# A change to a kernel

A Trainium2 kernel in raw Bass. Each change is traced through the code before it is run; then its result is given, and at the end why.

## The inputs

From the reference program:

~~~python
kernel_name = 'mk_gnn_preln_d4_gnn_r16_af5de2'
~~~

The reference program's inputs, by name, type and shape:

~~~text
x: float32 [3125, 512]
src: int32 [53125]
dst: int32 [53125]
edge_weight: float32 [53125]
L0_gnn_W: float32 [512, 512]
L1_gnn_W: float32 [512, 512]
L1_gnn_b: float32 [512]
L2_gnn_W1: float32 [512, 512]
L2_gnn_b1: float32 [512]
L2_gnn_W2: float32 [512, 512]
L2_gnn_b2: float32 [512]
L3_gnn_Ws: float32 [8, 512, 64]
L3_gnn_Wb: float32 [8, 64]
L3_gnn_a_w: float32 [8, 128]
L3_gnn_a_b: float32 [8]
~~~

## The kernel

This version passes the check below. Parts that the changes do not touch are left out, as marked.

~~~python
import numpy as np
import concourse.bass as bass
from concourse import mybir
from contextlib import ExitStack
F32 = mybir.dt.float32
I32 = mybir.dt.int32
F32R = mybir.dt.float32r
BF16 = mybir.dt.bfloat16
F16 = mybir.dt.float16
ALU = mybir.AluOpType
ACT = mybir.ActivationFunctionType
AX = mybir.AxisListType
# ... lines 13 to 15 left out
    def mark(self, instruction):
        instruction.then_inc(self.sem, 1)
        self.n += 1
def build(nc, x_in, src_in, dst_in, w_in, W0_in, W1_in, b1_in, G1_in, g1_in, G2_in, g2_in,
          Ws_in, Wb_in, aw_in, ab_in, out):
    N, D = x_in.shape
    E = src_in.shape[0]
    H, _, DP = Ws_in.shape
    TN = 125
    TILES = N // TN
# ... lines 26 to 44 stand in the diff
    JOINT = 3
    LAST = 1
# ... lines 47 to 53 stand in the diff
    KB = D // 128
    EC = 4
    EP = CHUNKS // EC
    EROW = EC * CE
    RING = 11
    SELS = 12
    SB = 4
    SGROUPS = STEPS // SB
# ... lines 62 to 82 left out
    BLOCKS = 7
    BLOCK_ENDS = [TILES * (b + 1) // BLOCKS for b in range(BLOCKS)]
    LAGS = ((8, "turned"), (10, "first"), (12, "turned_y"), (14, "second"), (18, "turned_h"), (20, "scores"), (23, "rows"))
    SCORES_FROM = (13, 23, 34)
    SLOPE = 0.2
# ... lines 88 to 94 stand in the diff
    TURNED_AT = 27
    Z_AT, Z_OUT = 59, 67
    DEN_AT, DEN_W = 448, 24
    FIX = RS // 2
    FIXES = STEPS // FIX
# ... lines 100 to 114 left out
    SIGNALS = ALONE + (STEPS - ALONE) // SB
# ... lines 116 to 119 left out
    assert STEPS % SB == 0 and SELS % SB == 0 and ALONE % SB == 0 and ALONE >= TILES + SB - 1
    assert RING > SB + NAGG and SELS >= 2 * SB and DEG_END + 3 * TILES < STEPS
    assert RING >= 7 + KB and STEPS % LOADED_TILES == 0
    assert KB * D == 2 * H * CE and NG * UG == STEPS and STEPS % TC == 0 and TC * 3 * H <= 512
    assert 4 * RS <= DEN_AT <= 512 - DEN_W and DEN_W == 3 * H and XB <= FIX and FIX * H <= 512 and TN % 2 == 1
    assert TN <= PLACES_W and PLACES_W + 2 * XB * H <= 512
    assert all((FIX * n - FIX_ON) <= FIX * n // XB * XB for n in range(1, FIXES)) and FIX_IN < FIX
    assert RS % 2 == 0 and SK <= 128 and 2 * CTH <= 512 and SPL % 16 == 0 and CT % CA == 0
    assert TILES * TN == N and RB * RS == STEPS and EP * EC == CHUNKS and KB * 128 == D and H * DP == D
    ctx = ExitStack()
    with ctx:
        def sb(name, shape, dt=F32):
            return ctx.enter_context(nc.sbuf_tensor(name, shape, dt))
        def signal(name):
            return ctx.enter_context(nc.semaphore(name))
        V, A, P, G, S = nc.vector, nc.scalar, nc.tensor, nc.gpsimd, nc.sync
        edge_rows = nc.dram_tensor("edge_rows", (CHUNKS, 3 * CE), I32, kind="Internal").ap()
        table = [nc.dram_tensor(f"table{n}", (N, D), F32, kind="Internal").ap() for n in range(2)]
        counts_dram = nc.dram_tensor("edge_counts", (N, TILES * TN), F16, kind="Internal").ap()
        h2_dram = nc.dram_tensor("h2_halves", (N, 2 * D), F16, kind="Internal").ap()
# ... lines 140 to 146 left out
        big = sb("big", [128, 5632])
        stage = sb("stage", [128, 5 * D])
        sel_room = sb("sel", [CE, SLOT_W])
# ... lines 150 to 154 left out
        ident = sb("ident", [128, 128])
        node_iota = sb("node_iota", [128, TN])
        ones = sb("ones", [128, 128])
        eps = sb("eps", [128, 1])
        src_t = sb("src_t", [CE, STEPS], I32)
        dl_t = sb("dl_t", [CE, STEPS])
        w_t = sb("w_t", [CE, STEPS])
        tile_row = sb("tile_row", [1, STEPS], I32)
        end_row = sb("end_row", [1, -(-TILES // LOADED) * LOADED], I32)
        past = sb("past", [1, TILES], I32)
        alone_end = sb("alone_end", [1, TILES], I32)
        tid_row = sb("tid_row", [1, -(-TILES // LOADED) * LOADED], I32)
        thr_i = sb("thr_i", [128, TILES - 1], I32)
# ... lines 168 to 171 left out
        den_room = sb("den", [128, TILES * DEN_W])
# ... lines 173 to 184 left out
        score_room = sb("node_scores", [128, 2 * TILES * H])
        u_all, t_all = (score_room[0:TN, n * TILES * H:(n + 1) * TILES * H].rearrange("p (t h) -> p t h", h=H) for n in range(2))
# ... lines 187 to 194 left out
        iota_i = stage[:, 0:TN].bitcast(I32)
        gstep_i = sb("gstep_i", [BRS, BRB], I32)
        gstep_f = sb("gstep_f", [BRS, BRB])
        gnumber = sb("gnumber", [BRS, BRB])
        group_no = sb("group_no", [BRS, BRB])
        gchunk = sb("gchunk", [BRS, BRB], I32)
        gbase = sb("gbase", [BRS, BRB])
        step_i = sb("step_i", [RS, RB], I32)
        step_f = sb("step_f", [RS, RB])
        place_i = sb("place_i", [128, 1], I32)
        tile_i = sb("tile_i", [128, TILES - 1], I32)
# ... lines 206 to 210 left out
        gstep = sb("gstep", [RS, RB], I32)
        zero = sb("zero", [RS, CE])
        flags_room = sb("flags8", [128, 2 * STEPS])
        flags8 = flags_room[0:H, :].rearrange("p (a i) -> p a i", a=2)
        spare = sb("spare", [128, 6, D])
        banks = ctx.enter_context(nc.psum_tensor("banks", [128, 8, 512], F32))
        bank = [banks[:, n, :] for n in range(8)]
        tiles, upper = banks[:, 0:NAGG, :], banks[:, 4:4 + NAGG, :]
# ... lines 219 to 222 left out
        flat_spare = spare[:, :, :].rearrange("p a b -> p (a b)")
        flat_stage = stage[:, :]
        def hbuf(n):
            return stage[0:TN, n % 2 * D:(n % 2 + 1) * D]
        def zbuf(n):
            return stage[0:TN, (2 + n % 3) * D:(3 + n % 3) * D]
        raw_w = big[:, 4 * FW:4 * FW + KB * D].rearrange("p (k d) -> p k d", k=KB)
        raw_w0 = flat_ring[:, 7 * D:11 * D].rearrange("p (k d) -> p k d", k=KB)
# ... lines 231 to 237 stand in the diff
            return slot16[n % SLOTS][0:TN, s * TN:(s + 1) * TN]
        HOT_W = KEY_W // 2 + (TN + 1) // 2
        key_hot = [flat_spare[:, n * HOT_W:n * HOT_W + KEY_W // 2].bitcast(F16) for n in range(HOTS)]
        low_hot = [flat_spare[:, n * HOT_W + KEY_W // 2:(n + 1) * HOT_W].bitcast(F16)[:, 0:TN] for n in range(HOTS)]
# ... lines 242 to 271 stand in the diff
        T2 = TILES * TILES
        first = flat_acc[:, 0:TILES + 1]
        count, chunk0, key, rank, pos_count, pos_chunk0, pos_end, pos_first = (
            flat_acc[:, (2 + n) * 32:(2 + n) * 32 + TILES] for n in range(8))
        shift, move = (flat_acc[:, (10 + n) * 32:(10 + n) * 32 + TILES] for n in range(2))
        before, after = (flat_acc[:, (12 + n) * 32:(12 + n) * 32 + TILES + 1] for n in range(2))
# ... lines 278 to 282 left out
        ed = flat_ring[0:EP, 0:3 * D].bitcast(I32).rearrange("p (c a e) -> p c a e", c=EC, a=3)
        edf = flat_ring[0:EP, 0:3 * D].rearrange("p (c a e) -> p c a e", c=EC, a=3)
        dst_f = den_room[0:EP, 0:EROW]
        dst_junk = flat_ring[0:EP, 4 * D:5 * D]
        step_rows = [flat_ring[0:RS, (3 + b) * D:(3 + b) * D + 3 * CE] for b in range(RB)]
        rsf = big[0:RS, 0:RB * 2 * CE].rearrange("p (b a e) -> p b a e", b=RB, a=2)
        dst_rows = big[0:RS, RB * 2 * CE:RB * 2 * CE + RB * CE // 2].bitcast(BF16).rearrange("p (b e) -> p b e", b=RB)
        hot = big[:, 0:TILES * STEPS // 2].bitcast(BF16).rearrange("p (t i) -> p t i", t=TILES)
        s_hi, s_lo, srcm = (stage[:, n * STEPS:(n + 1) * STEPS] for n in range(3))
        lo_hot = stage[:, 3 * STEPS:3 * STEPS + 2 * SB * 64].bitcast(BF16).rearrange("p (q n) -> p q n", n=128)
        src_rows = [big[0:RS, 5 * FW // 2 + n * FW // 2:3 * FW + n * FW // 2].bitcast(BF16).rearrange("p (b e) -> p b e", b=RB) for n in range(3)]
        src_p, src_r, src_int = (big[0:RS, (8 + n) * FW:(9 + n) * FW].rearrange("p (b e) -> p b e", b=RB) for n in range(3))
        keep, nlast, pf, pb_ = (big[0:RS, n * FW:(n + 1) * FW].rearrange("p (b e) -> p b e", b=RB) for n in range(4))
        row8 = big[0:H, 4 * FW:4 * FW + 4 * (STEPS + 2)].rearrange("p (a i) -> p a i", a=4)
# ... lines 297 to 299 left out
        w3 = [big[:, 8 * FW:8 * FW + D], big[:, 8 * FW + D:8 * FW + 2 * D], stage[:, 3 * D:4 * D], stage[:, 4 * D:5 * D]]
        raw_wh = big[:, 4 * FW:4 * FW + KB * D].rearrange("p (k h j) -> p k h j", k=KB, h=H)
        aw_bc = big[:, 8 * FW:8 * FW + 2 * D].rearrange("p (s h j) -> p s h j", s=2, h=H)
        prod = stage[:, 0:D].rearrange("p (h j) -> p h j", h=H)
        wb_bc = big[:, 10 * FW:10 * FW + D]
# ... lines 305 to 313 left out
        ue = big[:, 4 * FW:4 * FW + STEPS * H].rearrange("p (i h) -> p i h", h=H)
# ... lines 315 to 332 left out
        inner16 = big[0:RS, 0:FW].bitcast(BF16).rearrange("p (b e c) -> p b e c", b=RB, c=2)[:, :, :, 1]
        ident16 = ident[:, :].bitcast(BF16).rearrange("p (e c) -> p e c", c=2)[:, :, 1]
        less_ident = zero[0:RS, 0:RS]
        fixes = [stage[0:RS, n * FIX * H:(n + 1) * FIX * H].rearrange("p (j h) -> p j h", h=H) for n in range(2)]
        PARTS = stage[:, 2 * D:2 * D + 2 * XB * DEN_W]
        parts4 = PARTS.rearrange("p (q i s h) -> p q i s h", q=2, s=3, h=H)
        parts4_hi = PARTS.bitcast(BF16).rearrange("p (q i c b) -> p q i c b", q=2, i=XB, b=2)[:, :, :, :, 1]
        exps_hi = big[:, 4 * FW:4 * FW + STEPS * H].bitcast(BF16).rearrange("p (i h b) -> p i h b", h=H, b=2)[:, :, :, 1]
        places16 = flat_sel[:, 0:SELS * TN].bitcast(BF16).rearrange("p (s c b) -> p s c b", s=SELS, b=2)[:, :, :, 1]
        den_p = upper[0:TN, :, DEN_AT:DEN_AT + DEN_W]
# ... lines 343 to 345 left out
        zeros = ident[0:1, 1:TN + 1]
        wide = b2_bc[0:1, :]
# ... lines 348 to 356 left out
            return acc[:, t, 0:KB * TN].rearrange("p (k n) -> p k n", k=KB) if t >= TILES - LATE // 2 else late_rows[t % 2]
        def rows_made(t):
            return acc[0:TN, t, :] if t >= TILES - LATE else rows3_out[t % 2]
        def count_bank(k):
            return bank[(5, 0, 1, 2)[k % 4]]
# ... lines 362 to 368 stand in the diff
        pads = signal("pads")
        rows_loaded = [signal(f"rows_loaded{q}") for q in range(5)]
        x_first = signal("x_first")
        w0_in = signal("w0_in")
# ... lines 373 to 430 left out
        scanned, ex_turned, alpha_ok = signal("scanned"), signal("ex_turned"), signal("alpha_ok")
        cor_in, cor_ok = signal("cor_in"), signal("cor_ok")
        den_open = signal("den_open")
        fix_in, fix_mm, fixed, parts_ok = signal("fix_in"), signal("fix_mm"), signal("fixed"), signal("parts_ok")
# ... lines 435 to 441 stand in the diff
        dense_ok = signal("dense_ok")
        z_free = signal("z_free")
        h2_ok = signal("h2_ok")
        fin_v = signal("fin_v")
        out_st = signal("out_st")
        full = E // EROW
        rest = E - full * EROW
# ... lines 449 to 453 left out
        def step_value(n):
            layer, i = divmod(n, STEPS)
            return SIGNALS * layer + (i + 1 if i < ALONE else ALONE + (i - ALONE) // SB + 1)
# ... lines 457 to 460 left out
        assert all(i <= ACC0 + j for j, i in enumerate(IN_ACC))
# ... lines 462 to 466 left out
        assert len(early_group) == len(early) == TILES + 14 and len(early_groups) == len(got_early)
# ... lines 468 to 472 left out
        X_FIRST, X_AGAIN, H2_IN = 32, 32 + 32 * XQ, 32 + 32 * XQ + 32 * HQ
# ... lines 474 to 477 left out
        def sel_value(layer, i):
            return i + 1 if layer == 0 else STEPS + (layer - 1) * SGROUPS + i // SB + 1
# ... lines 480 to 492 left out
        def vector_program():
# ... lines 494 to 522 left out
            def iota_row(layer):
                V.tensor_copy(iota_p, node_iota[:, :]).then_inc(iota_in, 1)
                V.wait_ge(iota_in, layer + 1)
            def hot_rows(layer, i):
# ... lines 527 to 529 left out
                V.wait_ge(stepped, step_value(n + SB - 1 - SELS))
                to = sel[:, n % SELS:n % SELS + SB, :]
                V.tensor_tensor(to, iota_p[:, None, :].to_broadcast([CE, SB, TN]),
                                dl_t[:, i:i + SB, None].to_broadcast([CE, SB, TN]), ALU.is_equal).then_inc(sel_ok, 1)
# ... lines 534 to 536 left out
            V.tensor_copy(node_iota[:, :], iota_i[:, :]).then_inc(consts, 1)
            V.tensor_copy(step_f[:, :], step_i[:, :]).then_inc(consts, 1)
            V.tensor_copy(tile_f[:, :], tile_i[:, :]).then_inc(consts, 1)
            V.tensor_copy(place[:, 0:1], place_i[:, :]).then_inc(consts, 1)
            V.memset(ones[:, :], 1.0).then_inc(consts, 1)
            V.memset(eps[:, :], EPS).then_inc(consts, 1)
            V.wait_ge(consts, 6)
            own.mark(V.tensor_scalar(out=less_place[:, :], in0=place[:, :], scalar1=-1.0, scalar2=None, op0=ALU.mult))
            for to, at, less in ((digit, SPL, SPL), (low_digit, SA, 1)):
                own.mark(V.tensor_scalar(out=to[:, :], in0=place[:, :], scalar1=float(at), scalar2=float(less), op0=ALU.is_ge, op1=ALU.mult))
            for to, of in ((hot_bias, CENTRE + 1), (hot_scale, 2)):
                own.mark(V.tensor_scalar(out=to[:, :], in0=place[:, :], scalar1=float(TN), scalar2=float(of), op0=ALU.is_ge, op1=ALU.mult))
            V.wait_ge(v_own, own.n)
            own.mark(V.tensor_tensor(less_place[:, :], less_place[:, :], hot_bias[:, :], ALU.add))
            V.wait_ge(v_own, own.n)
            own.mark(V.tensor_scalar(out=hot_bias[:, :], in0=hot_bias[:, :], scalar1=-1.0, scalar2=1.0, op0=ALU.mult, op1=ALU.add))
            own.mark(V.tensor_scalar(out=hot_scale[:, :], in0=hot_scale[:, :], scalar1=-1.0, scalar2=None, op0=ALU.add))
            own.mark(V.tensor_tensor(digit[:, :], place[:, :], digit[:, :], ALU.subtract))
            V.wait_ge(v_own, own.n)
# ... lines 556 to 563 stand in the diff
                V.wait_ge(consts, 8)
                for t in range(1, TILES):
                    if t > 1:
                        V.wait_ge(counted, t - 1)
                    V.tensor_scalar(out=dst_junk, in0=dst_f, scalar1=float(t * TN), scalar2=None, op0=ALU.is_lt,
# ... lines 569 to 576 left out
                def changes(to, of, room):
                    own.mark(V.memset(room[:, 0:1], 0.0))
                    own.mark(V.tensor_copy(room[:, 1:TILES + 1], of))
                    V.wait_ge(v_own, own.n)
                    own.mark(V.tensor_tensor(to, room[:, 1:TILES + 1], room[:, 0:TILES], ALU.subtract))
# ... lines 582 to 586 left out
                number = node_iota[:, 0:TILES]
# ... lines 588 to 590 left out
                own.mark(V.memset(first[:, TILES:TILES + 1], float(STEPS)))
# ... lines 592 to 612 left out
                own.mark(V.tensor_tensor(at_place, rank[:, None, :].to_broadcast([128, TILES, TILES]),
                                         number[:, :, None].to_broadcast([128, TILES, TILES]), ALU.is_equal))
# ... lines 615 to 717 left out
            def degrees():
# ... lines 719 to 743 left out
                for t in range(TILES):
                    yield
                    V.tensor_scalar(out=hot[:, t, :], in0=s_hi, scalar1=tid[:, t:t + 1], scalar2=None,
                                    op0=ALU.is_equal).then_inc(deg_hot, 1)
            def place_hots(g):
# ... lines 749 to 753 left out
                V.tensor_tensor(lo_hot[:, i % (2 * SB):i % (2 * SB) + SB, 0:TN], iota_p[:, None, :].to_broadcast([CE, SB, TN]),
                                s_lo[:, i:i + SB, None].to_broadcast([CE, SB, TN]), ALU.is_equal).then_inc(deg_place, 1)
# ... lines 756 to 817 left out
            def group_tables():
# ... lines 819 to 822 left out
                V.tensor_scalar(out=first_i[:, 0:GROUPS - 1], in0=bank[7][:, 0:GROUPS - 1], scalar1=-0.5,
                                scalar2=0.5 * EP * EROW, op0=ALU.mult, op1=ALU.add).then_inc(below, 1)
# ... lines 825 to 832 left out
                own.mark(V.tensor_tensor(place_of_tile, tid[:, :, None].to_broadcast([128, TILES, TILES]),
                                         node_iota[:, None, 0:TILES].to_broadcast([128, TILES, TILES]), ALU.is_equal))
                V.wait_ge(v_own, own.n)
                own.mark(V.tensor_scalar(out=steps_n, in0=steps_n, scalar1=1.0, scalar2=None, op0=ALU.add))
                V.wait_ge(v_own, own.n)
                yield
                yield from permuted(chunk_p, first_n[:, 0:GROUPS])
                yield from permuted(steps_p, steps_n)
                own.mark(V.tensor_tensor_scan(end_p, ones[:, 0:1].to_broadcast([128, GROUPS]), steps_p, 0.0, ALU.mult, ALU.add))
                own.mark(V.tensor_scalar(out=base_p.rearrange("p (t q) -> p t q", q=GT), in0=tid[:, :, None].to_broadcast([128, TILES, GT]),
                                         scalar1=float(TN), scalar2=None, op0=ALU.mult))
                V.wait_ge(v_own, own.n)
                yield
                own.mark(V.tensor_tensor(first_p, end_p, steps_p, ALU.subtract))
                own.mark(V.scalar_tensor_tensor(out=base_p.rearrange("p (t q) -> p t q", q=GT), in0=node_iota[:, None, 0:GT].to_broadcast([128, TILES, GT]),
                                                scalar=float(GW_N), in1=base_p.rearrange("p (t q) -> p t q", q=GT), op0=ALU.mult, op1=ALU.add))
                V.tensor_copy(group_end[:, 0:GROUPS], end_p[0:1, :]).then_inc(group_steps, 1)
                V.wait_ge(v_own, own.n)
                own.mark(V.tensor_tensor(shift_p, chunk_p, first_p, ALU.subtract))
                yield
                own.mark(V.tensor_tensor(begun_g, gstep_f[:, :, None].to_broadcast([BRS, BRB, GROUPS]),
                                         first_p[0:BRS, None, :].to_broadcast([BRS, BRB, GROUPS]), ALU.is_ge))
# ... lines 855 to 860 left out
                yield from steps_between(gbase[:, :], base_p, GROUPS)
                yield from steps_between(gnumber[:, :], shift_p, GROUPS)
# ... lines 863 to 865 left out
            def edge_keys():
                source, target, spare_row = (rows3[:, :, a, :] for a in range(3))
                whole = spare_row.bitcast(I32)
                V.wait_ge(rows_in, 16 * (RB + BRB))
                own.mark(V.tensor_scalar(out=whole, in0=source.bitcast(I32), scalar1=4195.0, scalar2=None, op0=ALU.mult))
# ... lines 871 to 878 left out
                own.mark(V.scalar_tensor_tensor(out=source, in0=spare_row, scalar=-float(TN), in1=source.bitcast(I32), op0=ALU.mult, op1=ALU.add))
                yield
                own.mark(V.tensor_tensor(target, target.bitcast(I32), gbase[:, :, None].to_broadcast([BRS, BRB, CE]), ALU.subtract))
# ... lines 882 to 886 left out
                own.mark(V.scalar_tensor_tensor(out=key_extra, in0=target, scalar=float(GW_N), in1=key_extra, op0=ALU.is_ge, op1=ALU.add))
# ... lines 888 to 892 left out
                V.scalar_tensor_tensor(out=spare_row, in0=spare_row, scalar=float(GW_N), in1=key_extra, op0=ALU.mult, op1=ALU.add).then_inc(keys_ok, 1)
                yield
                own.mark(V.memset(key_names, -1.0))
                V.wait_ge(keys_ok, 1)
                own.mark(V.tensor_copy(low_names, node_iota[:, :]))
                own.mark(V.tensor_scalar(out=prior[:, 0:TILES], in0=tid[:, :], scalar1=float(GW_N), scalar2=None, op0=ALU.mult))
                V.wait_ge(v_own, own.n)
                yield
                own.mark(V.tensor_tensor(key_names[:, 0:TILES * GW_N].rearrange("p (t r) -> p t r", r=GW_N),
                                         prior[:, 0:TILES, None].to_broadcast([128, TILES, GW_N]),
                                         node_iota[:, None, 0:GW_N].to_broadcast([128, TILES, GW_N]), ALU.add))
                yield
            def take_keys(b):
                V.wait_ge(keys_turned, b + 1)
                own.mark(V.tensor_copy(key_t[:, b * BRS:(b + 1) * BRS], bank[3][:, 128:128 + BRS]))
                own.mark(V.tensor_copy(group_row[:, b * BRS:(b + 1) * BRS], bank[3][0:1, 384:384 + BRS]))
                V.tensor_copy(low_t[:, b * BRS:(b + 1) * BRS], bank[3][:, 256:256 + BRS]).then_inc(keys_ok, 1)
# ... lines 910 to 916 stand in the diff
                V.tensor_scalar(out=dis[:, TILES:TILES + 1], in0=bank[6][0:TN, 0:1], scalar1=squares[0:TN, 1:2], scalar2=1e-20, op0=ALU.add,
                                op1=ALU.max).then_inc(square_ok, 1)
            def root_of_degrees():
                n = TILES + 1
# ... lines 921 to 974 left out
            for i in range(STEPS):
                if i >= SELS:
                    V.wait_ge(stepped, step_value(i - SELS))
                V.tensor_scalar(out=sel[:, i % SELS, :], in0=node_iota[:, :], scalar1=dl_t[:, i:i + 1],
                                scalar2=w_t[:, i:i + 1], op0=ALU.is_equal, op1=ALU.mult).then_inc(sel_ok, 1)
# ... lines 980 to 1032 left out
            def segment_flags():
# ... lines 1034 to 1048 left out
                V.tensor_tensor(row8[:, 2, 1:STEPS + 1], row8[:, 0, 1:STEPS + 1], row8[:, 1, 1:STEPS + 1],
                                ALU.is_equal).then_inc(fl_edge, 1)
# ... lines 1051 to 1225 left out
            def src_hot(k):
# ... lines 1227 to 1229 left out
                V.tensor_scalar(out=sp_hot[k % 3][0:SK], in0=sp[k % NB][0:SK], scalar1=digit[0:SK, 0:1], scalar2=None,
                                op0=ALU.is_equal).then_inc(sp_ok, 1)
# ... lines 1232 to 1260 left out
            def target_sum(c):
                V.wait_ge(te_mm, (c + 1) * TC // SB)
# ... lines 1263 to 1415 left out
        def scalar_program():
# ... lines 1417 to 1421 left out
            def ln_relu(g, t, to):
                q = g % 4
                A.wait_ge(ln_bias, g + 1)
                A.activation(to, x[0:TN, t, :], ACT.Relu, bias=rstd[:, q, 1:2], scale=rstd[:, q, 0:1]).then_inc(ln_h, 1)
            def split_high(raw):
                for k in range(KB):
                    A.wait_ge(w0_in if k < KB // 2 else w_in_sb, 16)
                    A.copy(wh[:, k, :], raw[:, k, :]).then_inc(w_hi, 1)
            def rows_high(g, relu=False):
# ... lines 1431 to 1433 left out
                A.activation(hTh[:, g % 2, :, :].rearrange("p k n -> p (k n)"), turned_bank(g)[:, 0:KB * TN],
                             ACT.Relu if relu else ACT.Copy).then_inc(pj_hi, 1)
            def set_bank(n, layer, t):
                if layer == LAST:
                    own.mark(A.activation(den_p[:, n, :], ident[0:TN, 0:DEN_W], ACT.Copy, scale=0.0))
                    A.wait_ge(a_own, own.n)
                A.activation(bank[n][0:TN, :], ident[0:TN, 0:1].to_broadcast([TN, D]), ACT.Copy, scale=0.0).then_inc(fresh, 1)
            end_regs = [A.alloc_register(f"end{n}") for n in range(LOADED)]
            def keep_tiles(layer):
                for t in range(TILES):
                    n = (t + layer) % NAGG
                    if t % LOADED == 0:
                        A.reg_load(end_regs, end_row[0:1, t:t + LOADED])
                    end = nc.s_assert_within(A.snap(end_regs[t % LOADED]) & 511, 1, SIGNALS,
# ... lines 1448 to 1451 left out
                    else:
                        own.mark(A.copy(den[:, t, :], den_p[:, n, :]))
                        A.wait_ge(a_own, own.n)
                        A.copy(acc[0:TN, t, :], bank[n][0:TN, :]).then_inc(kept, 1)
# ... lines 1456 to 1458 left out
                    if layer == 0:
                        count_groups(COUNTS_FIRST + COUNTS_EACH * t, COUNTS_FIRST + COUNTS_EACH * (t + 1))
            def count_groups(first_g, end_g):
                for g in range(first_g, min(end_g, GROUPS - 1)):
                    if g >= 2:
                        A.wait_ge(group_counted, g - 1)
                    A.activation(count_junk[g % 2], dst_f, ACT.Sign, bias=group_bias[0:EP, g:g + 1],
                                 accum_out=group_counts[:, g:g + 1]).then_inc(group_counted, 1)
            def take_groups():
                A.wait_ge(group_steps, 1)
                for n in range(GROUPS):
                    t, q = divmod(n, GT)
                    if q == 0:
                        A.reg_load(end_regs[0:GT], group_end[0:1, n:n + GT])
                        if t >= MAKES:
                            wait_stored(A, COUNTS_N + t - MAKES)
# ... lines 1475 to 1486 stand in the diff
                    A.wait_ge(x_new, TILES + k - 1)
                A.activation(sums[k % 2], count_bank(k)[0:TN, :], ACT.Relu, scale=dis_out[:, k:k + 1]).then_inc(kept, 1)
            def keep_second_sums(k):
                A.wait_ge(dense_ok, TILES + k + 1)
# ... lines 1491 to 1494 left out
                A.activation(sums[k % 2], sum_bank(k)[0:TN, :], ACT.Copy, scale=1.0 / ROW_SCALE).then_inc(kept, 1)
# ... lines 1496 to 1500 left out
            A.wait_ge(consts, 6)
            for n in range(TILES + 5):
# ... lines 1503 to 1517 left out
                if 0 <= t < TILES:
# ... lines 1519 to 1521 left out
                    A.copy(zbuf(t), bank[6 + t % 2][0:TN, :]).then_inc(pj_out, 1)
# ... lines 1523 to 1525 left out
            for k in range(KB):
                A.wait_ge(w_turned, k + 1)
                A.copy(wh[:, k, :], bank[4 + k]).then_inc(w_hi, 1)
# ... lines 1529 to 1531 left out
            A.wait_ge(consts, 8)
            count_groups(0, COUNTS_FIRST)
# ... lines 1534 to 1540 left out
            def dst_hot(k):
# ... lines 1542 to 1544 left out
                if k >= 3:
                    A.wait_ge(te_mm, (k - 2) * UG // SB)
                A.activation(dp_hot[k % 3][0:TN + 1], dp[k % NB][0:TN + 1], ACT.Relu, bias=hot_bias[0:TN + 1, :],
                             scale=hot_scale[0:TN + 1, :]).then_inc(dp_ok, 1)
            def repeat(b, back):
                A.copy(repeated(b, back).rearrange("p (h e) -> p h e", e=CE),
# ... lines 1551 to 1555 left out
            def edge_scores(b, half):
# ... lines 1557 to 1561 left out
                A.copy(zr[:, b, h0:h0 + 4, :].rearrange("p h e -> p (h e)"), bank[6 + half][0:RS, :]).then_inc(sc_z, 1)
# ... lines 1563 to 1592 left out
        def tensor_program():
# ... lines 1594 to 1608 left out
            tile_regs = [P.alloc_register(f"tile{n}") for n in range(LOADED_TILES)]
# ... lines 1610 to 1640 left out
            P.wait_ge(consts, 6)
            for n in range(TILES + 5):
# ... lines 1643 to 1658 left out
                if n == TURNED_AT:
                    P.wait_ge(rows_ready, 1)
                    for b in range(RB):
                        for a in range(3):
                            piece = step_rows[b][:, 2 * CE:3 * CE] if a == 2 else rsf[:, b, a, :]
                            P.transpose(bank[a][:, b * RS:(b + 1) * RS], piece, ident[0:RS, 0:RS])
                        last = P.transpose(bank[3][0:1, b * RS:(b + 1) * RS], tstep[:, b:b + 1], ident[0:RS, 0:RS])
                    last.then_inc(rows_turned, 1)
            def degree_group(g, q):
                P.wait_ge(deg_place, g + 1)
                for e in range(SB):
                    last = P.matmul(degrees_at(), lo_hot[:, q * SB + e, 0:TN], hot[:, :, g * SB + e],
                                    start=False, stop=True, skip_group_check=True)
                last.then_inc(deg_sum, 1)
            def open_banks():
                for n in range(NAGG):
                    P.matmul(bank[n][0:TN, :], zeros, wide, start=True, stop=True).then_inc(opened, 1)
# ... lines 1676 to 1678 left out
            for k in range(KB):
# ... lines 1680 to 1683 left out
                for m in range(KB):
                    last = P.transpose(bank[4 + k][:, m * 128:(m + 1) * 128], raw_w[:, m, k * 128:(k + 1) * 128], ident[:, :])
                last.then_inc(w_turned, 1)
            def turn_key_rows(b):
                P.wait_ge(keys_ok, b + 1)
                P.transpose(bank[3][:, 128:128 + BRS], rows3[:, b, 2, :], ident[0:BRS, 0:BRS])
                P.transpose(bank[3][:, 256:256 + BRS], rows3[:, b, 0, :], ident[0:BRS, 0:BRS])
                P.transpose(bank[3][0:1, 384:384 + BRS], group_no[:, b:b + 1], ident[0:BRS, 0:BRS]).then_inc(keys_turned, 1)
            groups = 0
            for i in range(STEPS):
# ... lines 1694 to 1698 left out
                if i == SUM_AT:
                    P.wait_ge(group_counted, GROUPS - 1)
                    P.wait_ge(pj_out, TILES + SUM_TILE - 1)
                    P.matmul(bank[7][:, 0:GROUPS - 1], ones[0:EP, :], group_counts, start=True, stop=True).then_inc(below, 1)
                if i == DEG_FROM:
                    P.wait_ge(w_lo, 2 * KB)
                    P.matmul(degrees_at(), zeros, wide[:, 0:TILES], start=True, stop=True)
# ... lines 1706 to 1721 left out
                        P.wait_ge(below, 3)
                    if k >= 2:
                        P.wait_ge(pj_out, TILES + k - 1)
                    project(TILES + k)
                if (i - TURN_KEYS_AT + 8) % 3 == 0 and 0 <= (i - TURN_KEYS_AT + 8) // 3 < BRB:
# ... lines 1727 to 1738 stand in the diff
                    turn_rows(2 * TILES - 1, h1_rows)
# ... lines 1740 to 1754 stand in the diff
                        last = P.matmul(to[0:TN, :], counts_at(n, s), acc16[0:TN, s, half * D:(half + 1) * D],
                                        start=(s == half == 0), stop=(s == TILES - 1 and half == 1))
                return last
            def first_sums_free(k):
                P.wait_ge(with_self, k + 1)
                if k >= SLOTS:
                    P.wait_ge(kept, TILES + k - SLOTS + 1)
                elif k:
                    P.wait_ge(taken, GROUPS)
            def flag_round(n):
                P.wait_ge(fl_edge, (2, 3, 5)[n])
                for b in range(RB):
                    for s in range(2):
                        if n == 1:
                            last = P.transpose(bank[7][0:RS, (b * 2 + s) * H:(b * 2 + s + 1) * H],
                                               row8[:, 2, 1 + s + b * RS:1 + s + (b + 1) * RS], ident[0:H, 0:H])
                        else:
                            last = P.transpose(bank[4 + 2 * s][0:H, b * RS:(b + 1) * RS], edge8[:, b, s, :], ident[0:RS, 0:RS])
# ... lines 1773 to 1792 left out
            made = dict.fromkeys(("turned1", "product1", "turned2", "turned3", "scores", "rows"), 0)
            def turn_sums(k):
# ... lines 1795 to 1798 left out
                if made["turned3"]:
                    P.wait_ge(s_rows, made["turned3"])
                turn(sums[k % 2], bank[4], g1_tr)
                made["turned1"] += 1
            def first_product(k):
# ... lines 1804 to 1807 left out
                if made["rows"]:
                    P.wait_ge(pj_out, 2 * TILES + made["rows"])
                product(0, bank[6][0:TN, :], g1_z)
                made["product1"] += 1
            def turn_first(k):
# ... lines 1813 to 1815 left out
                if made["scores"]:
                    P.wait_ge(s_out, made["scores"])
                turn(y_rows_at, bank[5], g2_tr)
                made["turned2"] += 1
# ... lines 1820 to 1827 left out
            def turn_last(k):
                P.wait_ge(ln_h, 3 * TILES + k + 1)
                P.wait_ge(g1_lo, made["turned1"])
# ... lines 1831 to 1834 left out
            def score_product(k):
                P.wait_ge(wa_ok, 1)
                P.wait_ge(s_rows, k + 1)
                P.wait_ge(g2_rows, made["turned2"])
# ... lines 1839 to 1844 left out
            def rows_product(k):
# ... lines 1846 to 1849 left out
                P.wait_ge(y_rows, made["product1"])
# ... lines 1851 to 1856 left out
            def second_sums(k, s0, s1):
# ... lines 1858 to 1863 left out
                for s in range(s0, s1):
                    if k < JOINT and s % HQ == 0:
                        P.wait_ge(rows_loaded[s // HQ], H2_IN)
# ... lines 1867 to 1943 left out
            def turn_scores(b, half):
                P.wait_ge(flags_set, 1)
                P.wait_ge(scanned, 2 * b + half + 1)
                for j in range(4):
                    to, h = bank[6 + half][:, j * RS:(j + 1) * RS], half * 4 + j
                    P.matmul(to, zr[:, b, h, :], ident[0:RS, 0:RS], start=True, stop=False)
# ... lines 1950 to 1962 left out
            for lane in range(2):
                for b in range(RB):
                    last = P.transpose(bank[lane][0:H, b * RS:(b + 1) * RS], edge8[:, b, lane, :], ident[0:RS, 0:RS])
# ... lines 1966 to 1968 left out
            for lane in range(2):
                P.wait_ge(carry, lane + 1)
                for b in range(RB):
                    last = P.transpose(bank[4 + lane][0:RS, b * H:(b + 1) * H], carried[lane][:, b * RS:(b + 1) * RS], ident[0:H, 0:H])
# ... lines 1973 to 1977 left out
            for n in range(NAGG):
                P.matmul(den_p[:, n, :], zeros, wide[:, 0:DEN_W], start=True, stop=True).then_inc(den_open, 1)
# ... lines 1980 to 1994 left out
        def gpsimd_program():
            def gather_first():
                for i in range(STEPS):
                    if i == GATHER_AT:
                        G.wait_ge(group_steps, 3)
                        for b in range(BRB):
                            G.indirect_dma_start(
                                out=group_rows[b].bitcast(I32), out_offset=None, in_=edge_rows[:, :],
                                in_offset=bass.IndirectOffsetOnAxis(ap=gchunk[:, b:b + 1], axis=0)).then_inc(rows_in, 16)
                    if i >= RING:
                        G.wait_ge(stepped, step_value(i - RING))
                    G.indirect_dma_start(
                        out=ring[:, i % RING, :], out_offset=None, in_=table[0][:, :],
                        in_offset=bass.IndirectOffsetOnAxis(ap=src_t[:, i:i + 1], axis=0)).then_inc(got[i % RING], 16)
            G.memset(ident[:, :], 0.0).then_inc(setup, 1)
            G.wait_ge(setup, 1)
            G.affine_select(out=ident[:, :], in_=ident[:, :], compare_op=ALU.not_equal, fill=1.0, base=0,
                            pattern=[[-1, 128]], channel_multiplier=1).then_inc(setup, 1)
            G.iota(iota_i, pattern=[[1, TN]], base=0, channel_multiplier=0).then_inc(setup, 1)
            G.iota(step_i[:, :], pattern=[[RS, RB]], base=0, channel_multiplier=1).then_inc(setup, 1)
            G.iota(place_i[:, :], pattern=[[0, 1]], base=0, channel_multiplier=1).then_inc(setup, 1)
            G.iota(tile_i[:, :], pattern=[[CE, TILES - 1]], base=CE, channel_multiplier=0).then_inc(setup, 1)
            G.iota(gstep_i[:, :], pattern=[[BRS, BRB]], base=0, channel_multiplier=1).then_inc(setup, 1)
            G.wait_ge(step_no, 2)
            G.wait_ge(lists_out, 16)
            for b in range(RB):
# ... lines 2021 to 2031 stand in the diff
            for k in GATHERED:
                if k == W3_GROUP:
                    G.wait_ge(pj_out, 3 * TILES)
                for i in range(k * UG, (k + 1) * UG):
                    G.indirect_dma_start(
                        out=ue[:, i, :], out_offset=None, in_=score_table[:, :],
                        in_offset=bass.IndirectOffsetOnAxis(ap=src_t[:, i:i + 1], axis=0)).then_inc(got_u[i // RS], 16)
            G.wait_ge(x_kept, 32 * TILES)
            for q in range(NB):
                G.wait_ge(sp_in[q], 48 * len(range(q, NP, NB)))
            for t in range(TILES - 3, TILES):
                wait_stored(G, LAST_N + t)
            def gather_early(q):
                for i in early_groups[q]:
                    G.indirect_dma_start(
                        out=rows_at(i), out_offset=None, in_=table[1][:, :],
                        in_offset=bass.IndirectOffsetOnAxis(ap=src_t[:, i:i + 1], axis=0)).then_inc(got_early[q], 16)
            for q in range(5):
                gather_early(q)
            G.wait_ge(dp_ok, NG)
            G.wait_ge(sp_ok, NP)
            for q in range(5, 7):
                gather_early(q)
            G.wait_ge(sc_mm, 2 * RB)
            for k, i in enumerate(ring_steps):
                n = ring_use(i)
                if k == RING - 5:
                    G.wait_ge(scanned, 2 * RB)
                if k == RING:
                    G.wait_ge(te_mm, STEPS // SB)
                    G.wait_ge(u_mm, NP * PAIRS)
                    gather_early(7)
                if k >= RING:
                    G.wait_ge(stepped, step_value(LAST * STEPS + ring_steps[k - RING]))
                G.indirect_dma_start(
                    out=rows_at(i), out_offset=None, in_=table[1][:, :],
                    in_offset=bass.IndirectOffsetOnAxis(ap=src_t[:, i:i + 1], axis=0)).then_inc(got[n % RING], 16)
        def sync_program():
# ... lines 2070 to 2074 left out
            def rows_of(dram, k):
                first = k // LOADED * LOADED
                if k == first or tids_of[0] != first:
                    S.reg_load(tid_regs, tid_row[0:1, first:first + LOADED])
                    tids_of[0] = first
                at = nc.s_assert_within(S.snap(tid_regs[k % LOADED]), 0, N - TN,
                                        skip_runtime_bounds_check_because="a tile's number times TN")
                return dram[bass.ds(at, TN), :], dram[bass.ds(at, TOP), :], dram[bass.ds(at + TOP, TN - TOP), :]
# ... lines 2083 to 2094 left out
            for a, arr in enumerate((src_in, dst_in, w_in)):
                e = edf if a == 2 else ed
                if even:
                    S.dma_start(e[0:even, :, a, :], arr[0:even * EROW].rearrange("(p c e) -> p c e", c=EC, e=CE)
                                ).then_inc(edges_in, 16)
                if full > even:
                    S.dma_start(e[even:full, :, a, :], arr[even * EROW:full * EROW].rearrange("(p c e) -> p c e", c=EC, e=CE)
                                ).then_inc(edges_in, 16)
                if rc:
                    S.dma_start(e[full:full + 1, 0:rc, a, :], arr[full * EROW:full * EROW + rc * CE]
                                .rearrange("(p c e) -> p c e", p=1, e=CE)).then_inc(edges_in, 16)
                if rest % CE:
                    S.dma_start(e[full:full + 1, rc, a, 0:rest % CE],
                                arr[full * EROW + rc * CE:E].rearrange("(p e) -> p e", p=1)).then_inc(edges_in, 16)
# ... lines 2109 to 2130 left out
            def store_counts(t):
                S.wait_ge(taken, GT * (t + 1))
# ... lines 2133 to 2148 left out
            def load_h2(k):
# ... lines 2150 to 2154 left out
                S.dma_start(acc16[0:TOP, k, :], h2_dram[k * TN:k * TN + TOP, :]).then_inc(rows_loaded[k // HQ], 16)
                S.dma_start(acc16[TOP:TN, k, :], h2_dram[k * TN + TOP:(k + 1) * TN, :]).then_inc(rows_loaded[k // HQ], 16)
# ... lines 2157 to 2292 left out
~~~

## The check

Each version is built for the chip and then run in the instruction-level simulator with its race detector on. The run must end, and the outputs must be finite and agree with the reference within bounds. A version can fail by a data race, a semaphore race, a deadlock, NaN or inf, wrong values, a read of memory that it has not written, or a refusal by the build. The simulator fills memory that was never written with NaN and refuses most reads of bytes that still belong to an earlier tile.

## Change 1, to the kernel above

~~~diff
--- before.py
+++ after.py
@@ -26,19 +26,20 @@
     CE = 128
     CHUNKS = -(-E // CE)
     STEPS = CHUNKS + TILES - 1
-    GT = 5
-    GW_N = TN // GT
+    GT = 7
+    GW_N = -(-TN // GT)
+    GW_LAST = TN - (GT - 1) * GW_N
     GROUPS = TILES * GT
     BSTEPS = CHUNKS + GROUPS - 1
     BRB = 5
     BRS = BSTEPS // BRB
-    HALF_S = (TILES + 1) // 2
-    HALF_W = HALF_S * GW_N
-    KEY_W = 2 * HALF_W
-    HOTS = 7
+    KEY_W = TILES * GW_N
+    HOTS = 10
+    GROUP_STEPS = 10
+    MADE = 4
     SLOTS = 4
     SLOT_W = TILES * TN // 2 + 1
-    MAKE_W = 2 * HALF_S * TN // 2
+    MAKE_W = SLOT_W
     MAKES = 3
     HQ = TILES // 5
     PASSED = 4 * HQ
@@ -47,7 +48,7 @@
     SQUARES_AT, H2_LATE_AT = 29, 10
     SUM_TILE = 10
     SUM_AT, GROUPS_AT, GATHER_AT, KEYS_AT, TURN_KEYS_AT = 192, 200, 296, 304, 334
-    COUNTS_FIRST, COUNTS_EACH = 24, 10
+    COUNTS_FIRST, COUNTS_EACH = 34, 14
     Z_RANGE = 32768.0
     RB = 4
     RS = STEPS // RB
@@ -88,7 +89,7 @@
     XQ = TILES // 5
     LOADED = 8
     LOADED_TILES = 20
-    assert BRS * BRB == BSTEPS and GT * GW_N == TN and E // CE == CHUNKS - 1 and TILES == 5 * HQ and BSTEPS % LOADED_TILES == 0
+    assert BRS * BRB == BSTEPS and 0 < GW_LAST <= GW_N and KEY_W <= 512 and BSTEPS % GROUP_STEPS == 0 and E // CE == CHUNKS - 1 and TILES == 5 * HQ
     Z_NORM = (D + 1.3) ** 0.5
     BEHIND = 8
     PLACES_AT = 24
@@ -231,7 +232,7 @@
         def h2_rows(k):
             return stage[0:TN, (2 + k % 3) * D:(3 + k % 3) * D].bitcast(F16)
         acc16 = flat_acc.bitcast(F16).rearrange("p (t c) -> p t c", c=2 * D)
-        made16 = [big[:, n * MAKE_W:(n + 1) * MAKE_W].bitcast(F16).rearrange("p (h s r) -> p h s r", h=2, r=TN) for n in range(MAKES)]
+        made16 = [big[:, n * MAKE_W:(n + 1) * MAKE_W].bitcast(F16)[:, 0:TILES * TN].rearrange("p (s r) -> p s r", r=TN) for n in range(MAKES)]
         slot16 = [flat_ring[:, n * SLOT_W:(n + 1) * SLOT_W].bitcast(F16)[:, 0:TILES * TN] for n in range(SLOTS - 1)]
         slot16.append(flat_sel[:, 0:SLOT_W].bitcast(F16)[:, 0:TILES * TN])
         def counts_at(n, s):
@@ -242,30 +243,30 @@
         assert HOTS * HOT_W <= 6 * D
         key_t, low_t = flags_room[:, 0:BSTEPS], den_room[:, 0:BSTEPS]
         group_counts = flags_room[0:EP, BSTEPS:BSTEPS + GROUPS - 1]
-        group_bias = flags_room[:, BSTEPS + GROUPS:BSTEPS + 2 * GROUPS - 1]
+        group_start = score_room[:, 0:GROUPS]
+        group_bias = score_room[:, 1:GROUPS]
         key_names = score_room[:, 0:KEY_W // 2].bitcast(F16)
         low_names = score_room[:, KEY_W // 2:KEY_W // 2 + (TN + 1) // 2].bitcast(F16)[:, 0:TN]
-        assert KEY_W // 2 + (TN + 1) // 2 <= 2 * TILES * H and BSTEPS + 2 * GROUPS <= 2 * STEPS and BSTEPS <= TILES * DEN_W
+        assert KEY_W // 2 + (TN + 1) // 2 <= 2 * TILES * H and BSTEPS + GROUPS <= 2 * STEPS and BSTEPS <= TILES * DEN_W
         unit16 = w_t[0:TN, 0:(TN + 1) // 2].bitcast(F16)[:, 0:TN]
         count_junk = [flat_spare[0:EP, 6 * D - (n + 1) * EROW // 2:6 * D - n * EROW // 2].bitcast(BF16) for n in range(2)]
         square_junk, bias_junk = flat_spare[:, 0:KB * D // 2].bitcast(BF16), flat_spare[:, KB * D // 2:(KB + 1) * D // 2].bitcast(BF16)
         tmp_z = [stage[0:TN, n * D:(n + 1) * D] for n in range(2)]
         group_row = flat_stage[0:1, 2 * D:2 * D + BSTEPS].bitcast(I32)
-        group_end = flat_stage[0:1, 1840:1840 + 128].bitcast(I32)
-        assert 3 * STEPS + 2 * SB * 64 <= 1840 and 2 * D + BSTEPS <= 1840 and 1840 + 128 <= 4 * D
+        group_end = flat_stage[0:1, 1840:1840 + GROUPS].bitcast(I32)
+        assert 3 * STEPS + 2 * SB * 64 <= 1840 and 2 * D + BSTEPS <= 1840 and 1840 + GROUPS <= 4 * D
         group_rows = [flat_spare[0:BRS, b * 3 * CE:(b + 1) * 3 * CE] for b in range(BRB)]
         rows3 = flat_spare[0:BRS, 0:BRB * 3 * CE].rearrange("p (b a e) -> p b a e", b=BRB, a=3)
         key_extra = flat_spare[0:BRS, BRB * 3 * CE:BRB * 4 * CE].rearrange("p (b e) -> p b e", b=BRB)
         gsq = TILES * TILES
         place_of_tile, tile_product = (flat_spare[:, n * gsq:(n + 1) * gsq].rearrange("p (a b) -> p a b", b=TILES) for n in range(2))
-        gap = 2 * gsq
+        gap, each = 2 * gsq, GROUPS + 1
         first_n = flat_spare[:, gap:gap + GROUPS + 1]
-        steps_n, chunk_p, steps_p, end_p, first_p, shift_p, base_p = (
-            flat_spare[:, gap + (n + 1) * 128:gap + (n + 1) * 128 + GROUPS] for n in range(7))
-        first_i = flat_spare[:, gap + 8 * 128:gap + 8 * 128 + GROUPS + 1].bitcast(I32)
-        prior = flat_spare[:, gap + 9 * 128:gap + 9 * 128 + GROUPS]
+        first_i = flat_spare[:, gap + each:gap + 2 * each].bitcast(I32)
+        steps_n, chunk_p, steps_p, end_p, first_p, shift_p, base_p, prior = (
+            flat_spare[:, gap + (n + 2) * each:gap + (n + 2) * each + GROUPS] for n in range(8))
         begun_g, weighed_g = (flat_spare[0:BRS, n * BRB * GROUPS:(n + 1) * BRB * GROUPS].rearrange("p (b g) -> p b g", g=GROUPS) for n in range(2))
-        assert BRB * GROUPS == gsq and gap + 10 * 128 <= 6 * D - EROW
+        assert 2 * BRB * GROUPS <= gap + 3 * each and gap + 10 * each <= 6 * D
         sums = [spare[0:TN, n, :] for n in range(2)]
         late_rows = [spare[:, 2 + n, 0:KB * TN].rearrange("p (k n) -> p k n", k=KB) for n in range(2)]
         rows3_out = [spare[0:TN, 4 + n, :] for n in range(2)]
@@ -362,7 +363,7 @@
         def sum_bank(k):
             return bank[k % NAGG]
         def made_bank(n):
-            return banks[:, 2 * n:2 * n + 2, 0:HALF_W]
+            return banks[:, n % MADE, 0:KEY_W]
         v_own, a_own = signal("v_own"), signal("a_own")
         setup = signal("setup")
         consts = signal("consts")
@@ -435,7 +436,7 @@
         square_ok = signal("square_ok")
         group_counted, group_steps = signal("group_counted"), signal("group_steps")
         keys_ok, keys_turned = signal("keys_ok"), signal("keys_turned")
-        hot_ok, built, room, taken = signal("hot_ok"), signal("built"), signal("room"), signal("taken")
+        hot_ok, low_ok, built, room, taken = signal("hot_ok"), signal("low_ok"), signal("built"), signal("room"), signal("taken")
         slot_in = [signal(f"slot_in{n}") for n in range(SLOTS)]
         with_self = signal("with_self")
         halves = signal("halves")
@@ -556,8 +557,12 @@
             own.mark(V.scalar_tensor_tensor(out=digit[:, :], in0=low_digit[:, :], scalar=-float(SA - SPL), in1=digit[:, :], op0=ALU.mult,
                                             op1=ALU.add))
             own.mark(V.tensor_copy(gstep_f[:, :], gstep_i[:, :]))
-            V.tensor_scalar(out=group_bias, in0=node_iota[:, 0:GROUPS - 1], scalar1=-float(GW_N), scalar2=0.5 - GW_N, op0=ALU.mult,
-                            op1=ALU.add).then_inc(consts, 1)
+            starts = group_start.rearrange("p (t q) -> p t q", q=GT)
+            own.mark(V.tensor_scalar(out=starts, in0=node_iota[:, 0:TILES, None].to_broadcast([128, TILES, GT]), scalar1=-float(TN), scalar2=0.5,
+                                     op0=ALU.mult, op1=ALU.add))
+            V.wait_ge(v_own, own.n)
+            V.scalar_tensor_tensor(out=starts, in0=node_iota[:, None, 0:GT].to_broadcast([128, TILES, GT]), scalar=-float(GW_N), in1=starts,
+                                   op0=ALU.mult, op1=ALU.add).then_inc(consts, 1)
             def step_tables():
                 V.wait_ge(edges_in, 16 * EDGE_DMAS)
                 V.tensor_copy(dst_f.rearrange("p (c e) -> p c e", c=EC), ed[:, :, 1, :]).then_inc(consts, 1)
@@ -910,7 +915,6 @@
             def step_hots(j):
                 if j >= HOTS:
                     V.wait_ge(built, j - HOTS + 1)
-                V.tensor_scalar(out=low_hot[j % HOTS], in0=low_names, scalar1=low_t[:, j:j + 1], scalar2=None, op0=ALU.is_equal).then_inc(hot_ok, 1)
                 V.tensor_scalar(out=key_hot[j % HOTS], in0=key_names, scalar1=key_t[:, j:j + 1], scalar2=None, op0=ALU.is_equal).then_inc(hot_ok, 1)
             def square_sum():
                 V.wait_ge(square_ok, 3)
@@ -1475,12 +1479,13 @@
                     end = nc.s_assert_within(A.snap(end_regs[q]) & 1023, 1, BSTEPS,
                                              skip_runtime_bounds_check_because="a group's steps end at 1 to BSTEPS")
                     A.wait_ge(built, end)
-                    pair = made_bank((n + 1) % 2)[0:TN]
-                    A.copy(made16[t % MAKES][0:TN, :, :, q * GW_N:(q + 1) * GW_N], pair.rearrange("p h (s r) -> p h s r", r=GW_N)).then_inc(taken, 1)
-                    if n + 2 >= GROUPS:
+                    made = made_bank(n + 1)[0:TN]
+                    width = GW_N if q < GT - 1 else GW_LAST
+                    A.copy(made16[t % MAKES][0:TN, :, q * GW_N:q * GW_N + width], made.rearrange("p (s r) -> p s r", r=GW_N)[:, :, 0:width]).then_inc(taken, 1)
+                    if n + MADE >= GROUPS:
                         continue
                     A.wait_ge(taken, n + 1)
-                    A.activation(pair, ident[0:TN, 0:1, None].to_broadcast([TN, 2, HALF_W]), ACT.Copy, scale=0.0).then_inc(room, 1)
+                    A.activation(made, ident[0:TN, 0:1].to_broadcast([TN, KEY_W]), ACT.Copy, scale=0.0).then_inc(room, 1)
             def keep_first_sums(k):
                 A.wait_ge(dense_ok, k + 1)
                 if k >= 2:
@@ -1727,12 +1732,11 @@
                     turn_key_rows((i - TURN_KEYS_AT + 8) // 3)
             P.wait_ge(kept, TILES)
             P.wait_ge(keys_ok, BRB + 1)
-            for pair in (1, 0):
-                P.matmul(bank[2 * pair][0:TN, 0:HALF_W], zeros, wide[:, 0:HALF_W], start=True, stop=True)
-                P.matmul(bank[2 * pair + 1][0:TN, 0:HALF_W], zeros, wide[:, 0:HALF_W], start=True, stop=True).then_inc(room, 1)
+            for v in range(1, MADE + 1):
+                P.matmul(bank[v % MADE][0:TN, 0:KEY_W], zeros, wide[:, 0:KEY_W], start=True, stop=True).then_inc(room, 1)
             for j in range(BSTEPS):
-                if j % LOADED_TILES == 0:
-                    P.reg_load(tile_regs, group_row[0:1, j:j + LOADED_TILES])
+                if j % GROUP_STEPS == 0:
+                    P.reg_load(tile_regs[0:GROUP_STEPS], group_row[0:1, j:j + GROUP_STEPS])
                 if j == 16:
                     P.wait_ge(ln_h, 2 * TILES)
                     P.wait_ge(pj_lo, 2 * TILES - 1)
@@ -1740,15 +1744,13 @@
                 if j == 36:
                     P.wait_ge(pj_out, 2 * TILES - 2)
                     project(2 * TILES - 1)
-                v = nc.s_assert_within(P.snap(tile_regs[j % LOADED_TILES]) & 127, 1, GROUPS,
+                v = nc.s_assert_within(P.snap(tile_regs[j % GROUP_STEPS]) & 255, 1, GROUPS,
                                        skip_runtime_bounds_check_because="a count of 1 to GROUPS comparisons")
-                P.wait_ge(hot_ok, 2 * (j + 1))
+                P.wait_ge(hot_ok, j + 1)
+                P.wait_ge(low_ok, j + 1)
                 P.wait_ge(room, v)
-                for h in range(2):
-                    to = banks[0:TN, bass.ds((v & 1) * 2 + h, 1), 0:HALF_W].rearrange("p a d -> p (a d)")
-                    last = P.matmul(to, low_hot[j % HOTS], key_hot[j % HOTS][:, h * HALF_W:(h + 1) * HALF_W],
-                                    start=False, stop=True, skip_group_check=True)
-                last.then_inc(built, 1)
+                to = banks[0:TN, bass.ds(v & (MADE - 1), 1), 0:KEY_W].rearrange("p a d -> p (a d)")
+                P.matmul(to, low_hot[j % HOTS], key_hot[j % HOTS], start=False, stop=True, skip_group_check=True).then_inc(built, 1)
             def dense(n, to, s0, s1):
                 for s in range(s0, s1):
                     for half in range(2):
@@ -2021,11 +2023,18 @@
                 G.indirect_dma_start(
                     out=step_rows[b].bitcast(I32), out_offset=None, in_=edge_rows[:, :],
                     in_offset=bass.IndirectOffsetOnAxis(ap=gstep[:, b:b + 1], axis=0)).then_inc(rows_in, 16)
+            def low_hots():
+                G.wait_ge(keys_ok, BRB + 1)
+                for j in range(BSTEPS):
+                    if j >= HOTS:
+                        G.wait_ge(built, j - HOTS + 1)
+                    G.tensor_scalar(out=low_hot[j % HOTS], in0=low_names, scalar1=low_t[:, j:j + 1], scalar2=None, op0=ALU.is_equal).then_inc(low_ok, 1)
             G.wait_ge(tables, 6)
             G.wait_ge(rows_turned, 1)
             for n in range(TILES - 3, TILES):
                 wait_stored(G, TABLE_N + n)
             gather_first()
+            low_hots()
             for q in range(2):
                 G.wait_ge(u_st[q], 16 * len(range(q, TILES, 2)))
             G.wait_ge(g2_z, TILES)
~~~

### Trace

1. The diff, hunk by hunk.
 - Constants: `GT` 5 to 7, `GW_N` 25 to 18, `GW_LAST` = 125-108 = 17, `KEY_W = TILES * GW_N`, `HOTS` 10, `GROUP_STEPS` 10, `MADE` 4, `MAKE_W = SLOT_W`.
 - `COUNTS_FIRST, COUNTS_EACH` become 34, 14; the asserts follow the new sizes.
 - `made16` loses its half axis. `group_bias` moves from `flags_room` to `score_room`. `group_end` and the group tables in `flat_spare` are repacked.
 - `made_bank` is one bank of four instead of a pair; signal `low_ok` is added.
 - The bias is now built in two Vector operations.
 - `step_hots` loses its low one-hot; Pool's `low_hots` makes it.
 - Scalar's copy and clear, and Tensor's opening, register loads and matmul, follow the new banks.

2. Sizes. The old `BRB * GROUPS == gsq` gives 25·TILES = TILES², so TILES = 25. `KB * 128 == D`, `KB * D == 2 * H * CE` and `DEN_W == 3 * H` (24) give H = 8, D = 512, KB = 4. STEPS is a multiple of 40 (20 and 8), above 334, and at most 448. The tightest case is 440.
 GROUPS = 175 and BSTEPS = STEPS + 150 = 590 there, with BRS = 118 and 590 % 10 = 0. For 360 or 400, BSTEPS is 510 or 550, also divisible by 10.
 The asserts hold: KEY_W = 450 ≤ 512; HOT_W = 225+63 = 288 and 2880 ≤ 3072; 288 ≤ 400; 590+175 = 765 ≤ 880; 590 ≤ 600; 1832 ≤ 1840; 1614 ≤ 1840; 2015 ≤ 2048; 1750 ≤ 1778; 3010 ≤ 3072. The smaller cases also fit: 510+175 = 685 ≤ 720.

3. Bias. `starts` is -125t + 0.5, then minus 18q. Entry n = 7t+q is 0.5 - base(n), and `group_bias = score_room[:, 1:GROUPS]` gives the boundary of group g+1. The old value was 0.5 - 25(g+1), the same meaning. The second operation follows `V.wait_ge(v_own, own.n)` and is still the seventh `consts` increment; Scalar reads after `A.wait_ge(consts, 8)`. `node_iota` has 125 columns, of which only 25 and 7 are read.
 Does `key_names` overwrite the bias too early? It is written after `V.wait_ge(rows_in, ...)`, whose gather follows `group_steps`, which follows the sum matmul behind `P.wait_ge(group_counted, GROUPS - 1)`. All bias reads are finished.

4. Counting. Scalar issues 34 counts, then 14 per tile: at t=0 34..47, at t=9 160..173. The old schedule (24, 10, 124 counts) also ended at t=9, so the wait at step 192 depends on the same kept tile. No new cycle arises.

5. Tables in `flat_spare`. The bases are: `first_n` 1250, `first_i` 1426, `steps_n` 1602, `chunk_p` 1778, `steps_p` 1954, `end_p` 2130, `first_p` 2306, `shift_p` 2482, `base_p` 2658, `prior` 2834 to 3009.
 `count_junk` occupies 2560..3071 and is no longer kept apart. Is it still live? Its Scalar writes all increment `group_counted`; Tensor waits for 174 before the matmul that supplies the boundaries in `bank[7]`. The printed writes of the tail come on Vector after its read of those boundaries, so the order holds through Tensor.
 `begun_g` and `weighed_g` span 0..1749, over `first_n`, `first_i` and most of `steps_n`. These were consumed by the end of `permuted(...)`, and `V.wait_ge(v_own, own.n)` after `first_p` precedes `begun_g`. The later `steps_between` calls read `base_p` and `shift_p`, above 1778. Gathered rows (0..1919) and `key_extra` (1920..2559) do not touch `prior`.

6. Keys. Tile s and target offset r give 18s + r, maximum 449, exact in F16. The names fill all 450 columns.
 Group q=6 is only 17 wide, yet the range test uses 18: does offset 17 admit a node of the next tile? It can land in column r=17, but Scalar copies `[:, :, 0:width]` with width 17, so it is dropped here and counted in its own group. The destination for q=6 is 108:125. For q=0 it is 0:18. No column is left unwritten.

7. Banks and `room`. The opening matmuls visit banks 1, 2, 3, 0 and bring `room` to 4. Group v uses bank `v & 3` and waits `room >= v`. Scalar's n=0 copies `made_bank(1)`, waits `taken`, clears bank 1 and makes `room` 5, which admits v=5 to bank 1. At n=87 it clears bank 0 (88 % 4) and makes `room` 92. The last clear is n=170, giving `room` 175; groups 172..175 are copied without a clear. Total 4+171 = 175 matches v=175.
 The Trainium skill's PSUM page says ScalarE writes leave `has_written` alone, so the opening matmul's bits remain set over columns 0..449 and later non-starting matmuls add to the zeros. Four different banks mean that a `first_mm` clears no sibling. Scalar reads a bank only after `built` reaches its end, so Tensor is then on another bank.
 Bank 3's key transposes are consumed before `P.wait_ge(keys_ok, BRB + 1)`. The first dense banks are 5, 0, 1, 2, and k≥1 waits `taken, GROUPS`.

8. Registers. Loads of ten from `group_row` end at 580..589. Mask 255 covers 175 (127 would not). Seven end registers fit `LOADED = 8`; mask 1023 covers 590.

9. Pool one-hots. `keys_ok` gets one increment from `edge_keys` and five from `take_keys`, so `G.wait_ge(keys_ok, BRB + 1)` means all of `low_t` is copied. `low_names` is written before a `v_own` wait that precedes those copies.
 At j=0..9 ten slots are filled; j=10 waits `built` 1, and j=589 waits `built` 580. Tensor waits both `hot_ok >= j+1` and `low_ok >= j+1`. Key and low words are disjoint inside a slot.
 The operands are all SBUF, which Pool may read, and each core uses its own partitions, so the skill's warning about different Q7 cores does not apply.

10. Slot 9's low part is 2817..2879 and crosses `prior` at 2834, read by the `key_names` addition. That read is followed on Vector's strict FIFO by the copies that raise `keys_ok`. Tensor's `group_row` read rests on the same order, since that copy is only marked on `v_own` before the `low_t` copy. Row transposes from the overlapped rows are complete because `take_keys` waits `keys_turned`.

11. Does Pool block anybody? `low_hots` follows the whole first gather, and its inputs come from Vector and Tensor, with Tensor's key transposes at steps 326..338. The printed group loop needs hot, room and projection signals, none behind a later Pool instruction. Later score writes to `score_room` follow dense work, which follows `taken` 175 and therefore all Pool reads.

12. `made16` is 3125 F16 values in 1563 words; three slots end at 4689 of 5632. The store waits `GT * (t + 1)`, but its transfer and the caller of `step_hots` are left out, so their use of the new shape cannot be confirmed.

13. No printed line fails. The riskiest new access is Pool's `low_hot` write, closed by `G.wait_ge(keys_ok, BRB + 1)`, `G.wait_ge(built, j - HOTS + 1)` and `P.wait_ge(low_ok, j + 1)`. The forecast is a pass, with residual risk in the omitted lines and the relaxed overlaps.

Verdict before the run: it passes the check (chance of passing: 78 in 100).

### Result

The version passed the check. It also gave the right result on a Trainium2 chip.

## Why change 1 passed

A near version deadlocked:

~~~text
DeadlockException: Deadlock detected!
simulate(): machine quiescent with 18 timeline(s) still parked — deadlock:
  Core 0: PE waits for ACT, ACT waits for PE.
  Core 0: PE is stuck at I-16920 (EventSemaphore, just before kernel.py:1707): group_counted (Sem233) is 134 and must be >= 174. ACT I-9559 (Activation, kernel.py:1469) would add 1, but comes 2 instructions after I-9555, where ACT is stuck; 39 more instructions would add to it.
  Core 0: ACT is stuck at I-9555 (Activation, kernel.py:1455): stepped (Sem178) is 193 and must be >= 206. PE I-16941 (Matmult, kernel.py:1637) would add 1, but comes 7 instructions after I-16920, where PE is stuck; 686 more i
~~~

From that version to this one:

~~~diff
--- before.py
+++ after.py
@@ -49,5 +49,5 @@
     SUM_TILE = 10
     SUM_AT, GROUPS_AT, GATHER_AT, KEYS_AT, TURN_KEYS_AT = 192, 200, 296, 304, 334
-    COUNTS_FIRST, COUNTS_EACH = 24, 10
+    COUNTS_FIRST, COUNTS_EACH = 34, 14
     Z_RANGE = 32768.0
     RB = 4
~~~

The place most likely to break is step `SUM_AT` = 192. Tensor there executes `P.wait_ge(group_counted, GROUPS - 1)`, and the change raises that target from 124 to 174. Scalar makes the counts between kept tiles, in `count_groups(COUNTS_FIRST + COUNTS_EACH * t, COUNTS_FIRST + COUNTS_EACH * (t + 1))`, and keeping a tile waits for Tensor's `stepped`.

With 34 and 14, tile t=9 brings the total to 34 + 10·14 = 174, so nothing after tile 9 is needed.

The near version kept 24 and 10. After t=10 it has 24 + 11·10 = 134 counts, exactly the message's `group_counted (Sem233) is 134 and must be >= 174`. The 40 missing counts (the message's 1 and 39) lie in t=11 to 14. Scalar is stuck on `stepped`, at 193 and needing 206; the next of the 13 increments it lacks comes 7 instructions after Tensor's stuck wait. Each engine waits for the other.

The old kernel, with 24 + 100 = 124, also finished at t=9. `COUNTS_FIRST, COUNTS_EACH = 34, 14` therefore keeps the schedule for the larger target.

The rule comes from the code and the message: counts demanded at a step must be issued before Scalar needs a later step. The result on the chip is stated for this version; no chip run of the near version is shown.

The trace in hindsight. The forecast was right. Step 4 decided it: it recounted 34, 14 to 173 at t=9 and matched the old 124. It did not work out that the old constants would reach 174 only at t=14, and step 13 named Pool's write as riskiest instead. One slip: step 5's "2834 to 3009"; `prior` is 175 wide and its last column is 3008, harmless. Steps 5 and 12 rest partly on left-out lines (`permuted`, `steps_between`, the store and the caller of `step_hots`). The pass shows no failure from these or from the overlap in step 10 in the runs made, without proving the left-out ordering.

To carry over. When a change raises the number of items one engine must count before another engine's wait at a fixed step, recompute after which kept tile the total is reached, and check that this tile needs no step beyond that wait.
